# A change to a kernel

A Trainium2 kernel in raw Bass. Each change is traced through the code before it is run; then its result is given, and at the end why.

## The inputs

From the reference program:

~~~python
kernel_name = 'mk_adaln_ffn_d1_seqx_r4_70ee34'
_drawn_inputs = setup_inputs
~~~

## The kernel

This version passes the check below.

~~~python
from contextlib import ExitStack
import concourse.bass as bass
from concourse import mybir
F32 = mybir.dt.float32
F32R = mybir.dt.float32r
I32 = mybir.dt.int32
U32 = mybir.dt.uint32
ALU = mybir.AluOpType
ACT = mybir.ActivationFunctionType
AX = mybir.AxisListType
P = 128
B, C, H = 64, 64, 512
N = B * C
NT = N // P
E, TOPK = 16, 4
NG, GS, TOPG = 4, 4, 2
SCALING = 2.5
I = 256
HK, IK = H // P, I // P
UP = HK * 2 * I
EW = UP + IK * H
NS = 8
NR = (N * TOPK + E * (P - 1)) // P
NRP = NR + NR % 2
RING = 4
BIG = 3.0e38
class Tile:
    def __init__(self, rnd, slot):
        self.rnd, self.slot = rnd, slot
    def __add__(self, d):
        return Tile(self.rnd + (self.slot + d) // RING, (self.slot + d) % RING)
    def done(self, d=0):
        return self.rnd * RING + (self.slot + d)
def tile_at(n):
    return Tile(n // RING, n % RING)
def run_tiles(eng, first, head, rounds, tail, step):
    for n in range(first, first + head):
        step(tile_at(n), n)
    start = first + head
    with eng.Fori(0, rounds) as turn:
        for j in range(RING):
            step(Tile(turn + (start + j) // RING, (start + j) % RING), None)
    for n in range(start + RING * rounds, start + RING * rounds + tail):
        step(tile_at(n), n)
def build(nc, x, itok, fside, cond_w, gate_w, expert_bias, ffn_w, out):
    x_rows = x.rearrange("b c t -> (b c) t")
    h_rows = nc.dram_tensor("h_rows", [N + P, H + E], F32).ap()
    with ExitStack() as ctx:
        def sb(name, shape, dt=F32):
            return ctx.enter_context(nc.sbuf_tensor(name, shape, dt))
        def ps(name):
            return ctx.enter_context(nc.psum_tensor(name, [P, 512], F32))
        def sem(name):
            return ctx.enter_context(nc.semaphore(name))
        ident = sb("ident", [P, P])
        before = sb("before", [P, P])
        ones = sb("ones", [P, P])
        key16 = sb("key16", [P, E])
        iota_lane = sb("iota_lane", [P, P])
        iota_tile = sb("iota_tile", [P, NRP])
        iota_full = sb("iota_full", [P, NT])
        token1 = sb("token1", [P, NT])
        pad_row = sb("pad_row", [P, 1])
        part_no = sb("part_no", [P, 1])
        itok_row = sb("itok_row", [1, B], I32)
        itok8 = sb("itok8", [NS, B], I32)
        subj1h = sb("subj1h", [NS, B])
        fside2 = sb("fside2", [NS, 2 * C])
        bias_tok = sb("bias_tok", [P, NT])
        gate_sb = sb("gate_sb", [P, HK * E])
        ebias = sb("ebias", [P, E])
        raw_w = sb("raw_w", [P, 2 * EW])
        split_w = sb("split_w", [P, 2 * 2 * EW], F32R)
        cond_sb = sb("cond_sb", [P, NS * C])
        x_all = sb("x_all", [P, NT, H])
        cw_ring = sb("cw_ring", [P, RING, P])
        tok_ring = sb("tok_ring", [P, RING, H + E])
        aT = sb("aT", [P, 2, H])
        xT_hi = sb("xT_hi", [P, 2, H], F32R)
        xT_lo = sb("xT_lo", [P, 2, H], F32R)
        silu, hid = aT[:, :, 0:I], aT[:, :, I:2 * I]
        hidT_hi = sb("hidT_hi", [P, 2, I], F32R)
        hidT_lo = sb("hidT_lo", [P, 2, I], F32R)
        y_ring = sb("y_ring", [P, RING, H])
        zeros = y_ring[:].rearrange("p r h -> p (r h)")[:, 0:H + E]
        gidx_s = [sb(f"gidx{s}", [P, 1], U32) for s in range(RING)]
        sidx_s = [sb(f"sidx{s}", [P, 1], U32) for s in range(RING)]
        scores = sb("scores", [P, NT * E])
        passing = [raw_w[:, EW + k * NT * E:EW + (k + 1) * NT * E] for k in range(TOPK + 2)]
        assert (TOPK + 2) * NT * E <= EW and (NR + E + 2) * E <= EW
        biased, t0, chosen = passing[0], passing[1], passing[2:]
        t1 = sb("t1", [P, NT * E])
        mask = sb("mask", [P, NT * E])
        small = [aT[:, k % 2, k // 2 * NT * NG:(k // 2 + 1) * NT * NG] for k in range(6)]
        red = sb("red", [P, NT])
        red2 = sb("red2", [P, NT])
        weights_te = sb("weights_te", [P, NT, E])
        slot_f = sb("slot_f", [P, NT, TOPK])
        slot_i = sb("slot_i", [P, NT * TOPK], I32)
        part_i = sb("part_i", [P, NT * TOPK], I32)
        slot_tile = sb("slot_tile", [P, NT, TOPK])
        slot_lane = sb("slot_lane", [P, NT, TOPK])
        e0 = sb("e0", [P, E])
        e1 = sb("e1", [P, E])
        tiles_e = sb("tiles_e", [P, E])
        used = sb("used", [1, E])
        turn_e = sb("turn_e", [1, E])
        turn_tmp = sb("turn_tmp", [1, E])
        n_used = sb("n_used", [1, 1])
        cmp_te = raw_w[0:1, EW:EW + NR * E]
        cmp_qe = raw_w[0:1, EW + NR * E:EW + (NR + E + 2) * E]
        order_f = sb("order_f", [1, E + 2])
        eid_f = sb("eid_f", [1, NR])
        turn_f = sb("turn_f", [1, NR + 1])
        prep_f = sb("prep_f", [1, NR])
        prep_t = sb("prep_t", [1, NR])
        order = sb("order", [1, E + 2], I32)
        eid = sb("eid", [1, NR], I32)
        turn_i = sb("turn_i", [1, NR + 1], I32)
        woff = sb("woff", [1, NR], I32)
        need = sb("need", [1, NR], I32)
        prep_odd = sb("prep_odd", [1, NR], I32)
        prep = sb("prep", [1, NR], I32)
        lane1h = sb("lane1h", [P, 2, TOPK, P], F32R)
        entry = sb("entry", [P, 2, TOPK, NRP], F32R)
        idx_all = sb("idx_all", [P, NR], U32)
        pad_tmp = sb("pad_tmp", [P, NR])
        psT = [ps(f"psT{i}") for i in range(2)]
        psGU = [ps(f"psGU{i}") for i in range(2)]
        psY = [ps(f"psY{i}") for i in range(2)]
        psH = ps("psH")
        psM = ps("psM")
        consts = sem("consts")
        pool_step = sem("pool_step")
        small_loaded = sem("small_loaded")
        raw_loaded = sem("raw_loaded")
        shared_loaded = sem("shared_loaded")
        hi_split = sem("hi_split")
        split_done = sem("split_done")
        x_in = [sem(f"x_in{s}") for s in range(RING)]
        cond_w_ready = sem("cond_w_ready")
        weights_ready = sem("weights_ready")
        weights_stored = sem("weights_stored")
        xhi_ready = sem("xhi_ready")
        hidhi_ready = sem("hidhi_ready")
        subj_ready = sem("subj_ready")
        bias_ps = sem("bias_ps")
        cond_done = sem("cond_done")
        h_ready = sem("h_ready")
        h_stored = [sem(f"h_stored{s}") for s in range(RING)]
        pads_stored = sem("pads_stored")
        a_xposed = sem("a_xposed")
        a_xT_ready = sem("a_xT_ready")
        logits_done = sem("logits_done")
        scored = sem("scored")
        dve = sem("dve")
        mask_ready = sem("mask_ready")
        prefix_done = sem("prefix_done")
        expert_tab = sem("expert_tab")
        entry_ready = sem("entry_ready")
        table_done = sem("table_done")
        slots_ready = sem("slots_ready")
        h_loaded = [sem(f"h_loaded{s}") for s in range(RING)]
        gathered = [sem(f"gathered{s}") for s in range(RING)]
        out_stored = [sem(f"out_stored{s}") for s in range(RING)]
        scattered = sem("scattered")
        idx_copied = sem("idx_copied")
        pool_clear = sem("pool_clear")
        xposed = sem("xposed")
        xT_ready = sem("xT_ready")
        gu_done = sem("gu_done")
        silu_ready = sem("silu_ready")
        hid_ready = sem("hid_ready")
        hid_xposed = sem("hid_xposed")
        hidT_ready = sem("hidT_ready")
        down_done = sem("down_done")
        y_ready = sem("y_ready")
        SMALL = 8 * 16
        COND = (0, RING, NT // RING - 1, 2)
        SHARED = (0, RING, NT // RING - 2, RING)
        TURNS = (NR - 4) // RING
        ROUTED = (NT, NR - 3 - RING * TURNS, TURNS, 3)
        LAST = NT + NR - 1
        def rows(t, ap):
            return ap[bass.ds(t.done() * P, P), 0:H]
        block = ctx.enter_context(nc.Block())
        @block.sync
        def _(sp):
            sp.dma_start(itok_row[:], itok.unsqueeze(0)).then_inc(small_loaded, 16)
            sp.dma_start(itok8[:], itok.partition_broadcast(NS)).then_inc(small_loaded, 16)
            for half in range(2):
                sp.dma_start(fside2[:, half * C:(half + 1) * C], fside).then_inc(small_loaded, 16)
                sp.dma_start(cond_sb[half * C:(half + 1) * C, :].rearrange("c (n d) -> c n d", d=C),
                             cond_w.rearrange("n c d -> c n d")).then_inc(small_loaded, 16)
            sp.dma_start(gate_sb[:], gate_w).then_inc(small_loaded, 16)
            sp.dma_start(ebias[:], expert_bias.partition_broadcast(P)).then_inc(small_loaded, 16)
            def load_x(t, n):
                if n is None or n >= RING:
                    sp.wait_ge(x_in[t.slot], t.rnd * 16)
                sp.dma_start(x_all[:, bass.ds(t.done(), 1), :].rearrange("p o h -> p (o h)"),
                             rows(t, x_rows)).then_inc(x_in[t.slot], 16)
            for n in range(RING):
                load_x(tile_at(n), n)
            def cond_step(t, n):
                if n is None or n + RING < NT:
                    load_x(t + RING, None if n is None else n + RING)
                elif n + RING == NT:
                    sp.dma_start(raw_w[:, 0:EW], ffn_w[E]).then_inc(shared_loaded, 16)
                sp.wait_ge(h_ready, t.done(1))
                sp.dma_start(rows(t, h_rows), tok_ring[:, t.slot, 0:H]).then_inc(h_stored[t.slot], 16)
            run_tiles(sp, 0, RING, NT // RING - 2, RING, cond_step)
            for s in range(RING):
                sp.wait_ge(h_stored[s], 16 * (NT // RING))
            def load_h(t):
                sp.dma_start(tok_ring[:, t.slot, 0:H], rows(t, h_rows)).then_inc(h_loaded[t.slot], 16)
            sp.wait_ge(a_xposed, NT)
            for n in range(RING - 1):
                load_h(tile_at(n))
            def shared_step(t, n):
                if n is None or n + 3 < NT:
                    if n is None or n > 0:
                        sp.wait_ge(xposed, t.done())
                    load_h(t + 3)
                sp.wait_ge(y_ready, t.done(1))
                sp.dma_start(rows(t, out), y_ring[:, t.slot, :]).then_inc(out_stored[t.slot], 16)
            run_tiles(sp, *SHARED, shared_step)
        @block.gpsimd
        def _(pool):
            count = [0]
            def link(ins):
                count[0] += 1
                ins.then_inc(pool_step, 1)
                pool.wait_ge(pool_step, count[0])
            link(pool.memset(cw_ring[:], 0.0))
            link(pool.memset(zeros, 0.0))
            link(pool.memset(ident[:], 0.0))
            link(pool.memset(ones[:], 1.0))
            link(pool.affine_select(out=ident[:], in_=ident[:], compare_op=ALU.not_equal, fill=1.0,
                                    base=0, pattern=[[-1, P]], channel_multiplier=1))
            link(pool.affine_select(out=before[:], in_=ones[:], compare_op=ALU.is_gt, fill=0.0,
                                    base=0, pattern=[[1, P]], channel_multiplier=-1))
            def iota(t, step, base, per_partition):
                link(pool.iota(t[:], [[step, t.shape[1]]], base=base, channel_multiplier=per_partition,
                               allow_small_or_imprecise_dtypes=True))
            iota(key16, -1, E, 0)
            iota(iota_lane, 1, 0, 0)
            iota(iota_tile, 1, 0, 0)
            iota(iota_full, P, 0, 0)
            iota(token1, P, 1, 1)
            iota(pad_row, 0, N + 1, 1)
            iota(part_no, 0, 0, 1)
            pool.sem_inc(consts, 1)
            pool.dma_start(h_rows[N:N + P, :], zeros).then_inc(pads_stored, 16)
            pool.dma_start(out[N:N + P, :], zeros[:, 0:H]).then_inc(pads_stored, 16)
            pool.wait_ge(small_loaded, SMALL)
            def cond_step(t, n):
                for half in range(2):
                    subject = pool.value_load(itok_row[0:1, bass.ds(t.done() * 2 + half, 1)],
                                              min_val=0, max_val=NS - 1)
                    if half == 0 and (n is None or n >= RING):
                        pool.wait_ge(cond_done, t.done(1 - RING))
                        pool.sem_inc(pool_clear, 1)
                    a, b = half * C, half * C + C
                    pool.tensor_copy(cw_ring[a:b, t.slot, a:b],
                                     cond_sb[a:b, bass.ds(subject * C, C)]).then_inc(cond_w_ready, 1)
            run_tiles(pool, COND[0], COND[1], COND[2], 0, cond_step)
            def split(raw, high, low, turn):
                pool.tensor_copy(high, raw).then_inc(hi_split, 1)
                pool.wait_ge(hi_split, turn + 1)
                pool.tensor_tensor(low, raw, high.bitcast(F32), ALU.subtract).then_inc(split_done, 1)
            def slot_of(turn_mod):
                raw = raw_w[:, bass.ds(turn_mod * EW, EW)]
                return (raw, split_w[:, bass.ds(turn_mod * (2 * EW), EW)],
                        split_w[:, bass.ds(turn_mod * (2 * EW) + EW, EW)])
            def load_raw(turn, turn_mod):
                expert = pool.value_load(order[0:1, bass.ds(turn, 1)], min_val=0, max_val=E - 1)
                pool.dma_start(raw_w[:, bass.ds(turn_mod * EW, EW)],
                               ffn_w[bass.ds(expert, 1), :, :].rearrange("o p w -> (o p) w")
                               ).then_inc(raw_loaded, 16)
            pool.wait_ge(cond_w_ready, 2 * NT)
            pool.wait_ge(shared_loaded, 16)
            split(*slot_of(0), 0)
            pool.wait_ge(expert_tab, 1)
            load_raw(1, 1)
            pool.wait_ge(raw_loaded, 16)
            split(*slot_of(1), 1)
            pool.wait_ge(split_done, 2)
            load_raw(2, 0)
            pool.wait_ge(weights_ready, 1)
            pool.dma_start(h_rows[0:N, H:H + E].rearrange("(c p) e -> p c e", p=P), weights_te[:]
                           ).then_inc(weights_stored, 16)
            pool.wait_ge(weights_stored, 16)
            pool.wait_ge(slots_ready, 1)
            pool.wait_ge(pads_stored, 32)
            for s in range(RING):
                pool.wait_ge(h_stored[s], 16 * (NT // RING))
                pool.wait_ge(out_stored[s], 16 * (NT // RING))
            def copy_idx(dst, t, nth):
                pool.tensor_copy(dst[:], idx_all[:, bass.ds(t.done(-NT), 1)]).then_inc(idx_copied, 1)
                pool.wait_ge(idx_copied, nth)
            def gather(t, nth):
                copy_idx(gidx_s[t.slot], t, nth)
                pool.sem_inc(pool_clear, 1)
                pool.indirect_dma_start(tok_ring[:, t.slot, :], None, h_rows[:, :],
                                        bass.IndirectOffsetOnAxis(gidx_s[t.slot][:], 0)
                                        ).then_inc(gathered[t.slot], 16)
            def scatter(t, n, nth):
                copy_idx(sidx_s[t.slot], t, nth)
                pool.wait_ge(y_ready, t.done(1))
                if n != NT:
                    pool.wait_ge(scattered, t.done(-NT) * 16)
                pool.sem_inc(pool_clear, 1)
                pool.indirect_dma_start(out[:, :], bass.IndirectOffsetOnAxis(sidx_s[t.slot][:], 0),
                                        y_ring[:, t.slot, :], None, compute_op=ALU.add
                                        ).then_inc(scattered, 16)
            pool.wait_ge(xposed, NT)
            for n in range(3):
                gather(tile_at(NT + n), n + 1)
            def routed_step(t, n):
                r = t.done(-NT)
                if n is None or n + 3 <= LAST:
                    if n != NT:
                        pool.wait_ge(hid_ready, t.done())
                    gather(t + 3, r * 2 + (4 if n == NT else 3))
                    nth = r * 2 + 4
                else:
                    nth = 2 * (NR - 3) + 3 + (n - (LAST - 2))
                if n != NT:
                    scatter(t + -1, None if n is None else n - 1, nth)
                turn = pool.value_load(prep[0:1, bass.ds(r, 1)], min_val=0, max_val=E)
                with pool.If(turn):
                    pool.wait_ge(down_done, t.done())
                    odd = pool.value_load(prep_odd[0:1, bass.ds(r, 1)], min_val=0, max_val=1)
                    pool.wait_ge(raw_loaded, turn * 16)
                    pool.sem_inc(pool_clear, 1)
                    split(*slot_of(odd), turn)
                    pool.wait_ge(split_done, turn + 1)
                    pool.sem_inc(pool_clear, 1)
                    load_raw(turn + 1, 1 - odd)
            run_tiles(pool, *ROUTED, routed_step)
            scatter(tile_at(LAST), LAST, 2 * NR)
            pool.wait_ge(scattered, 16 * NR)
        @block.scalar
        def _(act):
            def cond_step(t, n):
                if n is None or 1 <= n <= NT:
                    act.wait_ge(a_xposed, t.done())
                    if n is None or n >= 3:
                        act.wait_ge(logits_done, t.done(-2))
                    act.activation(aT[:, (t.slot + 1) % 2, :], psT[(t.slot + 1) % 2][:], ACT.Copy
                                   ).then_inc(a_xT_ready, 1)
                if n is None or n >= 2:
                    act.wait_ge(logits_done, t.done(-1))
                    act.activation(scores[:, bass.ds(t.done(-2) * E, E)], psGU[t.slot % 2][:, 0:E],
                                   ACT.Sigmoid).then_inc(scored, 1)
            run_tiles(act, *COND, cond_step)
            def copy_xT(t, n):
                act.wait_ge(xposed, t.done(1))
                if n is None or n >= 2:
                    act.wait_ge(gu_done, t.done(-1))
                act.activation(xT_hi[:, t.slot % 2, :], psT[t.slot % 2][:], ACT.Copy).then_inc(xhi_ready, 1)
            def copy_hidT(t, n):
                act.wait_ge(hid_xposed, t.done(1))
                if n is None or n >= 2:
                    act.wait_ge(down_done, t.done(-1))
                act.activation(hidT_hi[:, t.slot % 2, :], psH[:, 0:I], ACT.Copy).then_inc(hidhi_ready, 1)
            def ffn(run, last):
                first = run[0]
                def step(t, n):
                    if n != first:
                        copy_hidT(t + -1, None if n is None else n - 1)
                    if n is None or n < last:
                        copy_xT(t + 1, None if n is None else n + 1)
                    act.wait_ge(gu_done, t.done(1))
                    if n is None or n >= 2:
                        act.wait_ge(hid_ready, t.done(-1))
                    act.activation(silu[:, t.slot % 2, :], psGU[t.slot % 2][:, 0:I], ACT.Silu
                                   ).then_inc(silu_ready, 1)
                copy_xT(tile_at(first), first)
                run_tiles(act, *run, step)
                copy_hidT(tile_at(last), last)
            ffn(SHARED, NT - 1)
            ffn(ROUTED, LAST)
        @block.tensor
        def _(pe):
            pe.wait_ge(consts, 1)
            pe.wait_ge(small_loaded, SMALL)
            pe.wait_ge(subj_ready, 1)
            subj = subj1h[:, :].rearrange("n (c two) -> n two c", two=2)
            for half in range(2):
                mm = pe.matmul(psH[:, half * NT:(half + 1) * NT], fside2[:], subj[:, half, :],
                               start=True, stop=True)
            mm.then_inc(bias_ps, 1)
            def transposes(dst, src, parts):
                for k in range(parts):
                    mm = pe.transpose(dst[:, k * P:(k + 1) * P], src[:, k * P:(k + 1) * P], ident[:])
                return mm
            def cond_step(t, n):
                if n is None or n < NT:
                    pe.wait_ge(x_in[t.slot], (t.rnd + 1) * 16)
                    pe.wait_ge(cond_w_ready, t.done(1) * 2)
                    if n is None or n >= 2:
                        pe.wait_ge(h_ready, t.done(-1))
                    pe.matmul(psY[t.slot % 2][:], cw_ring[:, t.slot, :],
                              x_all[:, bass.ds(t.done(), 1), :].rearrange("p o h -> p (o h)"),
                              start=True, stop=True).then_inc(cond_done, 1)
                if n is None or 1 <= n <= NT:
                    u = t + -1
                    pe.wait_ge(h_ready, t.done())
                    if n is None or n >= 3:
                        pe.wait_ge(a_xT_ready, t.done(-2))
                    transposes(psT[u.slot % 2], tok_ring[:, u.slot, 0:H], HK).then_inc(a_xposed, 1)
                if n is None or n >= 2:
                    pe.wait_ge(a_xT_ready, t.done(-1))
                    if n is None or n >= 4:
                        pe.wait_ge(scored, t.done(-3))
                    for k in range(HK):
                        mm = pe.matmul(psGU[t.slot % 2][:, 0:E], aT[:, t.slot % 2, k * P:(k + 1) * P],
                                       gate_sb[:, k * E:(k + 1) * E], start=(k == 0), stop=(k == HK - 1))
                    mm.then_inc(logits_done, 1)
            run_tiles(pe, *COND, cond_step)
            pe.wait_ge(scored, NT)
            pe.wait_ge(mask_ready, 1)
            pe.matmul(psH[:], before[:], mask[:], start=True, stop=True)
            pe.matmul(psM[:], ones[:], mask[:], start=True, stop=True).then_inc(prefix_done, 1)
            pe.wait_ge(split_done, 1)
            def xpose(t, n, routed):
                if routed:
                    pe.wait_ge(gathered[t.slot], (t.rnd - (NT // RING - 1)) * 16)
                else:
                    pe.wait_ge(h_loaded[t.slot], (t.rnd + 1) * 16)
                if n is None or n >= 2:
                    pe.wait_ge(xT_ready, t.done(-1))
                transposes(psT[t.slot % 2], tok_ring[:, t.slot, 0:H], HK).then_inc(xposed, 1)
            def xpose_hid(t, n):
                pe.wait_ge(hid_ready, t.done(1))
                if n is None or n >= 1:
                    pe.wait_ge(hidT_ready, t.done())
                transposes(psH, hid[:, t.slot % 2, :], IK).then_inc(hid_xposed, 1)
            def weights(t, routed):
                if not routed:
                    return lambda col: split_w[:, col:col + H]
                at = pe.value_load(woff[0:1, bass.ds(t.done(-NT), 1)], min_val=0, max_val=2 * EW)
                return lambda col: split_w[:, bass.ds(at + col, H)]
            def split_product(dst, high, low, slot, parts, w, col):
                for k in range(parts):
                    c = slice(k * P, (k + 1) * P)
                    for a, at in ((high, 0), (high, EW), (low, 0)):
                        mm = pe.matmul(dst, a[:, slot, c], w(at + col + k * H), start=(k == 0 and a is high and at == 0),
                                       stop=(k == parts - 1 and a is low))
                return mm
            def gate_up(t, n, w, needed):
                if needed is not None:
                    pe.wait_ge(split_done, needed)
                pe.wait_ge(xT_ready, t.done(1))
                if n is None or n >= 2:
                    pe.wait_ge(hid_ready, t.done(-1))
                split_product(psGU[t.slot % 2][:], xT_hi, xT_lo, t.slot % 2, HK, w, 0).then_inc(gu_done, 1)
            def down(t, n, w):
                pe.wait_ge(hidT_ready, t.done(1))
                if n is None or n >= 2:
                    pe.wait_ge(y_ready, t.done(-1))
                split_product(psY[t.slot % 2][:], hidT_hi, hidT_lo, t.slot % 2, IK, w, UP).then_inc(down_done, 1)
            def fill_slots(t, n):
                pe.wait_ge(entry_ready, t.done(1))
                for k in range(TOPK):
                    mm = pe.matmul(psM[:, 0:NRP], lane1h[:, t.slot % 2, k, :], entry[:, t.slot % 2, k, :],
                                   start=(n == 0 and k == 0), stop=(n == NT - 1 and k == TOPK - 1),
                                   skip_group_check=True)
                mm.then_inc(table_done, 1)
            def ffn(run, last, routed):
                first = run[0]
                def step(t, n):
                    prev = None if n is None else n - 1
                    w = weights(t, routed)
                    needed = None
                    if routed:
                        needed = pe.value_load(need[0:1, bass.ds(t.done(-NT), 1)], min_val=1, max_val=E + 1)
                    w_prev = weights(t + -1, routed) if n != first else None
                    if n != first:
                        xpose_hid(t + -1, prev)
                    if n is None or n < last:
                        xpose(t + 1, None if n is None else n + 1, routed)
                    gate_up(t, n, w, needed)
                    if n != first:
                        down(t + -1, prev, w_prev)
                        if not routed:
                            fill_slots(t + -1, prev)
                xpose(tile_at(first), first, routed)
                run_tiles(pe, *run, step)
                w = weights(tile_at(last), routed)
                xpose_hid(tile_at(last), last)
                down(tile_at(last), last, w)
                if not routed:
                    fill_slots(tile_at(last), last)
            ffn(SHARED, NT - 1, False)
            pe.wait_ge(expert_tab, 1)
            ffn(ROUTED, LAST, True)
        @block.vector
        def _(v):
            count = [0]
            def link(ins):
                count[0] += 1
                ins.then_inc(dve, 1)
                v.wait_ge(dve, count[0])
            def tt(o, a, b, op):
                link(v.tensor_tensor(o, a, b, op))
            v.wait_ge(consts, 1)
            v.wait_ge(small_loaded, SMALL)
            v.tensor_scalar(subj1h[:], itok8[:], part_no[0:NS, 0:1], None, ALU.is_equal).then_inc(subj_ready, 1)
            v.wait_ge(bias_ps, 1)
            for half in range(2):
                a, b = half * C, half * C + C
                link(v.tensor_copy(bias_tok[a:b, :], psH[a:b, half * NT:(half + 1) * NT]))
            def cond_step(t, n):
                v.wait_ge(cond_done, t.done(1))
                if n is None or n >= RING:
                    v.wait_ge(h_stored[t.slot], t.rnd * 16)
                    v.wait_ge(a_xposed, t.done(1 - RING))
                v.tensor_scalar(tok_ring[:, t.slot, 0:H], psY[t.slot % 2][:], bias_tok[:, bass.ds(t.done(), 1)],
                                None, ALU.add).then_inc(h_ready, 1)
            run_tiles(v, COND[0], COND[1], COND[2], 0, cond_step)
            def per_chunk(ap, n):
                return ap.rearrange("p (c n) -> p c n", n=n)
            def spread(ap, n):
                return ap.unsqueeze(2).to_broadcast([P, ap.shape[1], n])
            def over_chunks(ap):
                return ap.unsqueeze(1).to_broadcast([P, NT, ap.shape[1]])
            def pick(onehot, values, n, keys, again):
                val, one, tmp = per_chunk(values, n), per_chunk(onehot, n), per_chunk(t1[:, 0:NT * n], n)
                link(v.tensor_reduce(red[:], val, AX.X, ALU.max))
                tt(tmp, val, spread(red[:], n), ALU.is_equal)
                tt(tmp, tmp, over_chunks(keys), ALU.mult)
                link(v.tensor_reduce(red2[:], tmp, AX.X, ALU.max))
                tt(one, tmp, spread(red2[:], n), ALU.is_equal)
                if again:
                    link(v.scalar_tensor_tensor(out=values, in0=onehot, scalar=-BIG, in1=values,
                                                op0=ALU.mult, op1=ALU.add))
            v.wait_ge(scored, NT)
            tt(per_chunk(biased[:], E), per_chunk(scores[:], E), over_chunks(ebias[:]), ALU.add)
            four = biased[:, :].rearrange("p (g j) -> p j g", j=GS)
            hi1, lo1, hi2, lo2, s4, s5 = small
            tt(hi1, four[:, 0, :], four[:, 1, :], ALU.max)
            tt(lo1, four[:, 0, :], four[:, 1, :], ALU.min)
            tt(hi2, four[:, 2, :], four[:, 3, :], ALU.max)
            tt(lo2, four[:, 2, :], four[:, 3, :], ALU.min)
            tt(s4, hi1, hi2, ALU.max)
            tt(s5, hi1, hi2, ALU.min)
            tt(lo1, lo1, lo2, ALU.max)
            tt(s5, s5, lo1, ALU.max)
            tt(s4, s4, s5, ALU.add)
            pick(hi1, s4, NG, key16[:, E - NG:E], True)
            pick(hi2, s4, NG, key16[:, E - NG:E], False)
            tt(hi1, hi1, hi2, ALU.add)
            link(v.tensor_scalar(hi1, hi1, -1.0, BIG, ALU.add, ALU.mult))
            by_group = biased[:, :].rearrange("p (g j) -> p g j", j=GS)
            tt(by_group, by_group, spread(hi1, GS), ALU.add)
            for k in range(TOPK):
                pick(chosen[k][:], biased[:], E, key16[:], k < TOPK - 1)
            tt(mask[:], chosen[0][:], chosen[1][:], ALU.add)
            tt(t0[:], chosen[2][:], chosen[3][:], ALU.add)
            v.tensor_tensor(mask[:], mask[:], t0[:], ALU.add).then_inc(mask_ready, 1)
            v.wait_ge(mask_ready, 1)
            by_token = weights_te[:].rearrange("p c e -> p (c e)")
            tt(by_token, mask[:], scores[:], ALU.mult)
            link(v.tensor_reduce(red[:], weights_te[:], AX.X, ALU.add))
            link(v.tensor_scalar(red[:], red[:], 1e-20, None, ALU.add))
            link(v.reciprocal(red[:], red[:]))
            tt(weights_te[:], weights_te[:], spread(red[:], E), ALU.mult)
            v.tensor_scalar(by_token, by_token, SCALING, None, ALU.mult).then_inc(weights_ready, 1)
            v.wait_ge(prefix_done, 1)
            link(v.tensor_copy(t0[:], psM[:]))
            src, dst = t0, t1
            d = 1
            while d < NT:
                v.tensor_copy(dst[:, 0:d * E], src[:, 0:d * E])
                tt(dst[:, d * E:], src[:, d * E:], src[:, 0:(NT - d) * E], ALU.add)
                src, dst = dst, src
                d *= 2
            total = src[:, (NT - 1) * E:NT * E]
            steps = biased[:, :].rearrange("p (e j) -> p e j", j=NT)
            tt(steps, spread(total, NT), iota_full[:].unsqueeze(1).to_broadcast([P, E, NT]), ALU.is_gt)
            link(v.tensor_reduce(tiles_e[:], steps, AX.X, ALU.add))
            es, ed = tiles_e, e0
            d = 1
            while d < E:
                v.tensor_copy(ed[:, 0:d], es[:, 0:d])
                tt(ed[:, d:], es[:, d:], es[:, 0:E - d], ALU.add)
                es, ed = ed, (e1 if ed is e0 else e0)
                d *= 2
            ends = es
            starts = e0 if ends is e1 else e1
            tt(starts[:], ends[:], tiles_e[:], ALU.subtract)
            link(v.tensor_scalar(starts[:], starts[:], float(P), None, ALU.mult))
            link(v.tensor_tensor(dst[:], src[:], psM[:], ALU.subtract))
            tt(dst[:], dst[:], psH[:], ALU.add)
            tt(per_chunk(dst[:], E), per_chunk(dst[:], E), over_chunks(starts[:]), ALU.add)
            for k in range(TOPK):
                tt(src[:], chosen[k][:], dst[:], ALU.mult)
                link(v.tensor_reduce(slot_f[:, :, k], per_chunk(src[:], E), AX.X, ALU.add))
            link(v.tensor_copy(slot_i[:], slot_f[:].rearrange("p c k -> p (c k)")))
            link(v.tensor_scalar(part_i[:], slot_i[:], P.bit_length() - 1, None, ALU.logical_shift_right))
            link(v.tensor_copy(slot_tile[:].rearrange("p c k -> p (c k)"), part_i[:]))
            link(v.tensor_scalar(part_i[:], slot_i[:], P - 1, None, ALU.bitwise_and))
            link(v.tensor_copy(slot_lane[:].rearrange("p c k -> p (c k)"), part_i[:]))
            link(v.tensor_scalar(used[:], tiles_e[0:1, :], 0.0, None, ALU.is_gt))
            link(v.tensor_reduce(n_used[:], used[:], AX.X, ALU.add))
            qs, qd = used, turn_e
            d = 1
            while d < E:
                v.tensor_copy(qd[:, 0:d], qs[:, 0:d])
                tt(qd[:, d:], qs[:, d:], qs[:, 0:E - d], ALU.add)
                qs, qd = qd, (turn_tmp if qd is turn_e else turn_e)
                d *= 2
            tt(qd[:], qs[:], used[:], ALU.mult)
            expert_no = iota_tile[0:1, 0:E]
            qe = cmp_qe[:, :].rearrange("p (q e) -> p q e", e=E)
            tt(qe, iota_tile[0:1, 0:E + 2].unsqueeze(2).to_broadcast([1, E + 2, E]),
               qd[:].unsqueeze(1).to_broadcast([1, E + 2, E]), ALU.is_equal)
            tt(qe, qe, expert_no.unsqueeze(1).to_broadcast([1, E + 2, E]), ALU.mult)
            link(v.tensor_reduce(order_f[:, 1:E + 2], qe[:, 1:E + 2, :], AX.X, ALU.add))
            link(v.memset(order_f[:, 0:1], 0.0))
            link(v.tensor_copy(order[:], order_f[:]))
            te = cmp_te[:, :].rearrange("p (r e) -> p r e", e=E)
            tt(te, iota_tile[0:1, 0:NR].unsqueeze(2).to_broadcast([1, NR, E]),
               ends[0:1, :].unsqueeze(1).to_broadcast([1, NR, E]), ALU.is_ge)
            link(v.tensor_reduce(eid_f[:], te, AX.X, ALU.add))
            link(v.tensor_scalar(eid[:], eid_f[:], float(E - 1), None, ALU.min))
            tt(te, te, used[:].unsqueeze(1).to_broadcast([1, NR, E]), ALU.mult)
            link(v.memset(turn_f[:, 0:1], 0.0))
            link(v.tensor_reduce(turn_f[:, 1:NR + 1], te, AX.X, ALU.add))
            link(v.tensor_scalar(turn_f[:, 1:NR + 1], turn_f[:, 1:NR + 1], 1.0, n_used[:, 0:1], ALU.add, ALU.min))
            link(v.tensor_copy(turn_i[:], turn_f[:]))
            link(v.tensor_scalar(need[:], turn_f[:, 1:NR + 1], 1.0, None, ALU.add))
            link(v.tensor_scalar(turn_i[:], turn_i[:], 1, None, ALU.bitwise_and))
            link(v.tensor_scalar(woff[:], turn_i[:, 1:NR + 1], float(2 * EW), None, ALU.mult))
            tt(prep_t[:], turn_f[:, 1:NR + 1], turn_f[:, 0:NR], ALU.not_equal)
            link(v.tensor_scalar(prep_f[:], turn_f[:, 1:NR + 1], n_used[:, 0:1], None, ALU.is_lt))
            tt(prep_t[:], prep_t[:], prep_f[:], ALU.mult)
            link(v.tensor_scalar(prep_f[:], turn_f[:, 1:NR + 1], 1.0, None, ALU.add))
            tt(prep_t[:], prep_t[:], prep_f[:], ALU.mult)
            link(v.tensor_copy(prep[:], prep_t[:]))
            v.tensor_scalar(prep_odd[:], prep[:], 1, None, ALU.bitwise_and).then_inc(expert_tab, 1)
            def split_x(t):
                v.wait_ge(xhi_ready, t.done(1))
                v.tensor_tensor(xT_lo[:, t.slot % 2, :], psT[t.slot % 2][:], xT_hi[:, t.slot % 2, :].bitcast(F32),
                                ALU.subtract).then_inc(xT_ready, 1)
            def split_hid(t):
                v.wait_ge(hidhi_ready, t.done(1))
                v.tensor_tensor(hidT_lo[:, t.slot % 2, :], psH[:, 0:I], hidT_hi[:, t.slot % 2, :].bitcast(F32),
                                ALU.subtract).then_inc(hidT_ready, 1)
            def mix(t, n, expert):
                v.wait_ge(silu_ready, t.done(1))
                if n is None or n >= 2:
                    v.wait_ge(hid_xposed, t.done(-1))
                half = t.slot % 2
                gate, up = silu[:, half, :], psGU[half][:, I:2 * I]
                if expert is None:
                    ins = v.tensor_tensor(hid[:, half, :], gate, up, ALU.mult)
                else:
                    ins = v.scalar_tensor_tensor(out=hid[:, half, :], in0=gate,
                                                 scalar=tok_ring[:, t.slot, bass.ds(expert + H, 1)],
                                                 in1=up, op0=ALU.mult, op1=ALU.mult)
                ins.then_inc(hid_ready, 1)
            def finish(t, n, routed):
                v.wait_ge(down_done, t.done(1))
                if routed:
                    if n is None or n >= NT + RING:
                        v.wait_ge(scattered, t.done(1 - RING - NT) * 16)
                    else:
                        v.wait_ge(out_stored[t.slot], 16 * (NT // RING))
                    v.tensor_copy(y_ring[:, t.slot, :], psY[t.slot % 2][:]).then_inc(y_ready, 1)
                else:
                    if n is None or n >= RING:
                        v.wait_ge(out_stored[t.slot], t.rnd * 16)
                    elif n < 2:
                        v.wait_ge(pads_stored, 32)
                    v.tensor_tensor(y_ring[:, t.slot, :], psY[t.slot % 2][:],
                                    x_all[:, bass.ds(t.done(), 1), :].rearrange("p o h -> p (o h)"),
                                    ALU.add).then_inc(y_ready, 1)
            def make_entries(t, n):
                c = t.done()
                if n is None or n >= 2:
                    v.wait_ge(table_done, t.done(-1))
                half = t.slot % 2
                lanes = slot_lane[:, bass.ds(c, 1), :].rearrange("p o k -> p (o k)")
                v.tensor_tensor(lane1h[:, half], iota_lane[:].unsqueeze(1).to_broadcast([P, TOPK, P]),
                                lanes.unsqueeze(2).to_broadcast([P, TOPK, P]), ALU.is_equal)
                for k in range(TOPK):
                    ins = v.tensor_scalar(entry[:, half, k, :], iota_tile[:],
                                          slot_tile[:, bass.ds(c, 1), k:k + 1].rearrange("p o k -> p (o k)"),
                                          token1[:, bass.ds(c, 1)], ALU.is_equal, ALU.mult)
                ins.then_inc(entry_ready, 1)
            def ffn(run, last, routed):
                first = run[0]
                def step(t, n):
                    expert = None
                    if routed:
                        expert = v.value_load(eid[0:1, bass.ds(t.done(-NT), 1)], min_val=0, max_val=E - 1)
                    if n != first:
                        split_hid(t + -1)
                    if n is None or n < last:
                        split_x(t + 1)
                    mix(t, n, expert)
                    if n != first:
                        finish(t + -1, None if n is None else n - 1, routed)
                    if not routed:
                        make_entries(t, n)
                split_x(tile_at(first))
                run_tiles(v, *run, step)
                split_hid(tile_at(last))
                finish(tile_at(last), last, routed)
            ffn(SHARED, NT - 1, False)
            v.wait_ge(table_done, NT)
            link(v.tensor_scalar(pad_tmp[:], psM[:, 0:NR], 0.0, pad_row[:, 0:1], ALU.is_equal, ALU.mult))
            v.scalar_tensor_tensor(out=idx_all[:], in0=psM[:, 0:NR], scalar=-1.0, in1=pad_tmp[:],
                                   op0=ALU.add, op1=ALU.add).then_inc(slots_ready, 1)
            ffn(ROUTED, LAST, True)
def kernel(x, itok_B_0_7, fside_8xS_0, L0_cond_weights, L0_ffn_gate_weight, L0_ffn_expert_bias,
           L0_ffn_gate_proj, L0_ffn_up_proj, L0_ffn_down_proj, L0_ffn_shared_gate, L0_ffn_shared_up,
           L0_ffn_shared_down):
    import numpy as np
    import concourse.bacc as bacc
    from concourse.bass_utils import run_bass_kernel_spmd as run
    def columns(w):
        e, n, k = w.shape
        return w.transpose(0, 2, 1).reshape(e, k // P, P, n).transpose(0, 2, 1, 3)
    gate = np.concatenate([L0_ffn_gate_proj, np.asarray(L0_ffn_shared_gate)[None]])
    up = np.concatenate([L0_ffn_up_proj, np.asarray(L0_ffn_shared_up)[None]])
    down = np.concatenate([L0_ffn_down_proj, np.asarray(L0_ffn_shared_down)[None]])
    ffn_w = np.concatenate([np.concatenate([columns(gate), columns(up)], axis=3).reshape(E + 1, P, UP),
                            columns(down).reshape(E + 1, P, IK * H)], axis=2)
    arrays = {
        "x": np.ascontiguousarray(x),
        "itok": np.ascontiguousarray(itok_B_0_7),
        "fside": np.ascontiguousarray(fside_8xS_0),
        "cond_w": np.ascontiguousarray(L0_cond_weights),
        "gate_w": np.ascontiguousarray(columns(np.asarray(L0_ffn_gate_weight)[None])[0].reshape(P, HK * E)),
        "expert_bias": np.ascontiguousarray(L0_ffn_expert_bias),
        "ffn_w": np.ascontiguousarray(ffn_w),
    }
    nc = bacc.Bacc("TRN2", target_bir_lowering=False, num_devices=1)
    args = [nc.dram_tensor(n, a.shape, mybir.dt.from_np(a.dtype), kind="ExternalInput").ap()
            for n, a in arrays.items()]
    out = nc.dram_tensor("out", [N + P, H], F32, kind="ExternalOutput").ap()
    build(nc, *args, out)
    r = run(nc, [arrays], core_ids=[0])
    return r.results[0]["out"][:N].reshape(B, C, H)
~~~

## The check

Each version is built for the chip and then run in the instruction-level simulator with its race detector on. The run must end, and the outputs must be finite and agree with the reference within bounds. A version can fail by a data race, a semaphore race, a deadlock, NaN or inf, wrong values, a read of memory that it has not written, or a refusal by the build. The simulator fills memory that was never written with NaN and refuses most reads of bytes that still belong to an earlier tile. The race detector takes semaphore waits and drains, with what follows from them, as order. Queue order serves between TensorE's matmuls and transposes, except in the row-tile case below; on another engine it does not order a compute instruction's write after an earlier compute instruction's read, whatever the distance. It also counts as data races, when nothing orders them, two engines on one PSUM bank and 32-partition quadrant, reads included; two matmuls from different row tiles of one tiling mode into one bank and quadrant; and two Pool instructions in which different Q7 cores both read or both write the same 16 partitions, the cores being counted from each operand's start partition. A wait on an engine's compute instruction covers its earlier compute instructions. Most reads of SBUF or PSUM bytes last written under another tensor's name are refused, padding included.

## Change 1, to the kernel above

~~~diff
--- before.py
+++ after.py
@@ -135,7 +135,7 @@
         small_loaded = sem("small_loaded")
         raw_loaded = sem("raw_loaded")
         shared_loaded = sem("shared_loaded")
-        hi_split = sem("hi_split")
+        high_ready = sem("high_ready")
         split_done = sem("split_done")
         x_in = [sem(f"x_in{s}") for s in range(RING)]
         cond_w_ready = sem("cond_w_ready")
@@ -181,6 +181,9 @@
         TURNS = (NR - 4) // RING
         ROUTED = (NT, NR - 3 - RING * TURNS, TURNS, 3)
         LAST = NT + NR - 1
+        def split_slot(parity):
+            return (raw_w[:, bass.ds(parity * EW, EW)], split_w[:, bass.ds(parity * (2 * EW), EW)],
+                    split_w[:, bass.ds(parity * (2 * EW) + EW, EW)])
         def rows(t, ap):
             return ap[bass.ds(t.done() * P, P), 0:H]
         block = ctx.enter_context(nc.Block())
@@ -264,27 +267,23 @@
                     pool.tensor_copy(cw_ring[a:b, t.slot, a:b],
                                      cond_sb[a:b, bass.ds(subject * C, C)]).then_inc(cond_w_ready, 1)
             run_tiles(pool, COND[0], COND[1], COND[2], 0, cond_step)
-            def split(raw, high, low, turn):
-                pool.tensor_copy(high, raw).then_inc(hi_split, 1)
-                pool.wait_ge(hi_split, turn + 1)
+            def split_low(parity, turn):
+                raw, high, low = split_slot(parity)
+                pool.wait_ge(high_ready, turn + 1)
+                pool.sem_inc(pool_clear, 1)
                 pool.tensor_tensor(low, raw, high.bitcast(F32), ALU.subtract).then_inc(split_done, 1)
-            def slot_of(turn_mod):
-                raw = raw_w[:, bass.ds(turn_mod * EW, EW)]
-                return (raw, split_w[:, bass.ds(turn_mod * (2 * EW), EW)],
-                        split_w[:, bass.ds(turn_mod * (2 * EW) + EW, EW)])
             def load_raw(turn, turn_mod):
                 expert = pool.value_load(order[0:1, bass.ds(turn, 1)], min_val=0, max_val=E - 1)
                 pool.dma_start(raw_w[:, bass.ds(turn_mod * EW, EW)],
                                ffn_w[bass.ds(expert, 1), :, :].rearrange("o p w -> (o p) w")
                                ).then_inc(raw_loaded, 16)
             pool.wait_ge(cond_w_ready, 2 * NT)
-            pool.wait_ge(shared_loaded, 16)
-            split(*slot_of(0), 0)
+            split_low(0, 0)
             pool.wait_ge(expert_tab, 1)
             load_raw(1, 1)
+            split_low(1, 1)
             pool.wait_ge(raw_loaded, 16)
-            split(*slot_of(1), 1)
-            pool.wait_ge(split_done, 2)
+            pool.wait_ge(split_done, 1)
             load_raw(2, 0)
             pool.wait_ge(weights_ready, 1)
             pool.dma_start(h_rows[0:N, H:H + E].rearrange("(c p) e -> p c e", p=P), weights_te[:]
@@ -327,13 +326,13 @@
                     nth = 2 * (NR - 3) + 3 + (n - (LAST - 2))
                 if n != NT:
                     scatter(t + -1, None if n is None else n - 1, nth)
+                if n != NT:
+                    next_weights(r + -1)
+            def next_weights(r):
                 turn = pool.value_load(prep[0:1, bass.ds(r, 1)], min_val=0, max_val=E)
                 with pool.If(turn):
-                    pool.wait_ge(down_done, t.done())
                     odd = pool.value_load(prep_odd[0:1, bass.ds(r, 1)], min_val=0, max_val=1)
-                    pool.wait_ge(raw_loaded, turn * 16)
-                    pool.sem_inc(pool_clear, 1)
-                    split(*slot_of(odd), turn)
+                    split_low(odd, turn)
                     pool.wait_ge(split_done, turn + 1)
                     pool.sem_inc(pool_clear, 1)
                     load_raw(turn + 1, 1 - odd)
@@ -364,7 +363,17 @@
                 if n is None or n >= 2:
                     act.wait_ge(down_done, t.done(-1))
                 act.activation(hidT_hi[:, t.slot % 2, :], psH[:, 0:I], ACT.Copy).then_inc(hidhi_ready, 1)
-            def ffn(run, last):
+            def split_high(parity):
+                raw, high, low = split_slot(parity)
+                act.activation(high, raw, ACT.Copy).then_inc(high_ready, 1)
+            def next_weights(t):
+                turn = act.value_load(prep[0:1, bass.ds(t.done(-NT), 1)], min_val=0, max_val=E)
+                with act.If(turn):
+                    odd = act.value_load(prep_odd[0:1, bass.ds(t.done(-NT), 1)], min_val=0, max_val=1)
+                    act.wait_ge(raw_loaded, turn * 16)
+                    act.wait_ge(down_done, t.done())
+                    split_high(odd)
+            def ffn(run, last, routed):
                 first = run[0]
                 def step(t, n):
                     if n != first:
@@ -376,11 +385,19 @@
                         act.wait_ge(hid_ready, t.done(-1))
                     act.activation(silu[:, t.slot % 2, :], psGU[t.slot % 2][:, 0:I], ACT.Silu
                                    ).then_inc(silu_ready, 1)
+                    if routed:
+                        next_weights(t)
+                    elif n == first:
+                        act.wait_ge(raw_loaded, 16)
+                        split_high(1)
                 copy_xT(tile_at(first), first)
                 run_tiles(act, *run, step)
                 copy_hidT(tile_at(last), last)
-            ffn(SHARED, NT - 1)
-            ffn(ROUTED, LAST)
+            act.wait_ge(shared_loaded, 16)
+            split_high(0)
+            ffn(SHARED, NT - 1, False)
+            act.wait_ge(expert_tab, 1)
+            ffn(ROUTED, LAST, True)
         @block.tensor
         def _(pe):
             pe.wait_ge(consts, 1)
~~~

### Trace

1. The hunks, in order.
- Semaphore `hi_split` is renamed `high_ready`.
- New helper `split_slot(parity)`: the same slices of `raw_w` and `split_w` as the old `slot_of`.
- Pool: `split` becomes `split_low`, which waits `high_ready >= turn + 1` and does only the subtract. The `shared_loaded` wait goes. `split_low(1, 1)` comes before `wait_ge(raw_loaded, 16)`. The wait before `load_raw(2, 0)` goes from `split_done, 2` to `split_done, 1`.
- Pool `routed_step`: the weight preparation moves to `next_weights(r + -1)`, one step later, without the `down_done` and `raw_loaded` waits.
- ScalarE: new `split_high` (Copy of `raw` into `high`, increments `high_ready`) and `next_weights(t)`. `split_high(0)` comes before the shared loop, `split_high(1)` in shared step 0, and a wait on `expert_tab` before the routed loop.

2. Constants. N = 4096, NT = 32, UP = 2048, EW = 3072, NR = (16384 + 2032) // 128 = 143, LAST = 174. `raw_w` slot 0 is columns 0..3071, slot 1 is 3072..6143 and doubles as `passing`, `cmp_te`, `cmp_qe`.

3. Legality of `split_high`. An activation Copy from F32 SBUF to F32R SBUF, 3072 elements per partition. The Trainium skill, in "ScalarE: Activation LUTs", gives a free size of up to 64K for SBUF. The register offset `odd * EW` is a `bass.ds` slice of the kind ScalarE uses on `scores`. Nothing printed here points to a refusal.

4. Turn 0. ScalarE waits `shared_loaded, 16`, copies slot 0, `high_ready` = 1. Pool waits `high_ready >= 1`, reads raw and high, `split_done` = 1. The DMA into raw slot 0 is ordered before Pool's read through that chain, so the removed Pool wait is covered. PE waits `split_done, 1` before the shared loop.

5. Turn 1, and a possible cycle. Pool waits `expert_tab, 1`, so VectorE is done with slot 1 as scratch; `load_raw(1, 1)` brings `raw_loaded` to 16. ScalarE in shared step 0 runs `copy_xT(1)`, the Silu of tile 0, then `act.wait_ge(raw_loaded, 16)` and `split_high(1)`. That needs `expert_tab`, which VectorE raises before its own shared loop and which depends on `scored` and `prefix_done` only. `copy_xT(0)` needs `xposed >= 1` from PE, `xT_ready` comes from VectorE after `expert_tab`. None of these waits on ScalarE's `split_high(1)`. Pool blocks on `high_ready >= 2` before the `weights_te` store, which only the routed phase needs. No cycle. `high_ready >= 2` also orders Pool's read of raw slot 1 after its DMA.

6. `load_raw(2, 0)` against the readers of raw slot 0. The readers are ScalarE's `split_high(0)` and Pool's `split_low(0, 0)`. `split_done >= 1` can be met first only by `split_low(0, 0)`, whose completion follows `high_ready >= 1`. The overwrite is ordered after both. The threshold 1 is reached by the first increment on one engine. The added `wait_ge(raw_loaded, 16)` keeps the two loads from sharing the count, so `raw_loaded` 16 means load 1 and 32 means load 2. This closes for slot 0.

7. What the lowered wait drops: completion of `split_low(1, 1)` is no longer known to Pool at this point. It reads raw slot 1 and high slot 1, and writes low slot 1. Who touches those next?
- PE reads `split_w` slot 1 in routed tile r = 0 after `need[0]` = turn 1 + 1 = 2, `pe.wait_ge(split_done, needed)`. Ordered.
- raw slot 1 is overwritten by `load_raw(3, 1)` in `next_weights` with turn 2, odd 0, after `pool.wait_ge(split_done, 3)`. The check states that a wait on an engine's compute instruction covers its earlier compute instructions. Ordered.
- high slot 1 is rewritten at turn 3 by ScalarE after `raw_loaded >= 48`, which follows `split_done >= 3`. Ordered.
If only one expert is used, no later turn exists and nothing rewrites them.

8. Routed turn 2. `prep[0]` = (turn 1 != 0) × (1 < n_used) × 2 = 2, `prep_odd` = 0. ScalarE at t = 32 waits `raw_loaded >= 32` and `down_done >= 32`: down of tile 31 is complete, and it is the last PE reader of `split_w` slot 0, after every shared `gate_up`. It writes high slot 0; `high_ready` = 3. Pool's earlier read of high slot 0 in `split_low(0, 0)` precedes `load_raw(2, 0)`, hence `raw_loaded` 32. Pool's write of low slot 0 follows `high_ready >= 3`, which carries `down_done >= 32`. The removed Pool waits are both inherited through `high_ready`.

9. General turn k + 1, flagged at r0, the first tile of turn k. ScalarE waits `down_done >= t.done()` = down of tile r0 − 1, the last user of parity (k − 1) = parity (k + 1). `raw_loaded >= 16(k + 1)` needs `load_raw(k + 1)`, issued in Pool's `next_weights` for the first tile of turn k − 1, call it rp ≤ r0 − 1, at Pool step rp + 1 ≤ r0. Pool step r0 first waits `hid_ready >= t.done()` (mix of r0 − 1) and, in `scatter(r0 − 1)`, `y_ready` for tile r0 − 1. `finish(r0 − 1)` sits in VectorE step r0, after `mix(r0)`, which needs the Silu of r0. ScalarE issues that Silu before `next_weights(t)`. `down(r0 − 1)` needs `copy_hidT(r0 − 1)`, also earlier in ScalarE step r0. The load is therefore reachable while ScalarE is blocked.

10. The other direction: is the split ready when PE needs it? Turn k + 1 starts at tile r1 ≥ r0 + 1, and `gate_up(r1)` waits `split_done >= need[r1]` = k + 2. That increment is `split_low(odd, k + 1)`, now in Pool step r0 + 1, placed after `scatter(t + -1)` = scatter of tile r0. That scatter runs `pool.wait_ge(y_ready, t.done(1))` for tile r0, so it needs `finish(r0)`, which waits `down_done` for r0. On PE, `down(r0)` is issued in step r0 + 1 after `gate_up(r0 + 1)`.
- If r1 ≥ r0 + 2: `gate_up(r0 + 1)` needs only k + 1; `down(r0)`, `mix(r0 + 1)`, `finish(r0)`, scatter and `split_low` follow. No block.
- If r1 = r0 + 1, an expert holding exactly one tile: `gate_up(r0 + 1)` waits on `split_low`, behind `scatter(r0)`, behind `finish(r0)`, behind `down(r0)`, behind `gate_up(r0 + 1)`. A cycle. In the earlier code the split stood in step r0, behind `scatter(r0 − 1)` only.

11. Does such an expert occur? It needs 1 to 128 assignments of 16384, for a used expert other than the last used one. The mean is 1024, 8 tiles. The definition of `setup_inputs` is not printed, so the routing spread is unknown. The line `_drawn_inputs = setup_inputs` keeps the drawn inputs under a second name, which suggests that `setup_inputs` is then redefined to alter them; how is not shown.

12. The tail. `next_weights(r + -1)` covers r = 0..141; `prep[142]` is nonzero only if turn < n_used at the final tile, but a later used expert would need a tile beyond 142, so it is 0. ScalarE and Pool counts of `high_ready` agree. `next_weights` is defined before `run_tiles` calls the step. Pool's reads of `prep` follow its `expert_tab` wait, ScalarE's follow the new one.

13. Weighing. No unordered access was found; the riskiest, `load_raw(2, 0)` over raw slot 0, is closed by `split_done, 1`. The one fault is the cycle of step 10, certain on every schedule once a non-final expert owns a single tile, and absent otherwise. With evenly drawn routing the run ends correctly. With inputs altered to skew the routing, as step 11 makes plausible, a sparse expert is likely and PE stalls at `gate_up`. The forecast leans to the deadlock, with a pass close behind.

Verdict before the run: it deadlocks (chance of passing: 45 in 100).

### Result

The version deadlocked.

~~~text
DeadlockException: Deadlock detected!
simulate(): machine quiescent with 5 timeline(s) still parked — deadlock:
  Core 0: PL waits for DVE, DVE waits for ACT, ACT waits for PE, PE waits for PL.
  The program has branches, so an instruction said to be still to come may never run.
  Core 0: PL is stuck at I-1230 (RegisterAlu, just before kernel.py:312): y_ready (Sem159) is 128 and must be >= 129. DVE I-5654 (TensorCopy, kernel.py:689) adds 1 on each pass of its loop, and DVE is stuck in that loop at I-5677; 7 more instructions would add to it.
  Core 0: DVE is stuck at I-5677 (EventSemaphore, just before kernel.py:678): silu_ready (Sem154) is 129 and must be >= 130. ACT I-2255 (Activation, kernel.py:386) adds 1 on each pass of its loop, and ACT is stuck in that loop at I-2312; 6 more instructions would add to it.
  Core 0: ACT is stuck at I-2312 (EventSemaphore, just before kernel.py:386): gu_done (Sem153) is 129 and must be >= 130. PE I-3920 (Matmult, kernel.py:466) adds 1 on each pass of its loop, and PE is stuck in that loop at I-4002; 6 more instructions would add to it.
  Core 0: PE is stuck at I-4002 (RegisterAlu, just before kernel.py:466): split_done (Sem106) is 8 and must be >= 9. PL I-1144 (TensorTensor, kernel.py:274) adds 1 on each pass of its loop, and PL is stuck in that loop at I-1230; 6 more instructions would add to it.
  Core 0: SP is stuck at I-5862 (EventSemaphore, just after kernel.py:228): barrier_Pool_Activation_PE_DVE_SP_release (Sem97) is 0 and must be >= 1. PL I-5865 (EventSemaphore) would add 4, but comes 191 instructions after I-1230, where PL is stuck.
~~~

## Trying a fix

Step 10 found it. Tile 128 alone holds turn 7: Pool wants `y_ready` 129 inside `scatter`, while PE at tile 129 wants `split_done` 9, the increment behind that scatter. `next_weights(r + -1)` must precede the scatter, keeping its deferred step and ScalarE's share.

~~~diff
--- before.py
+++ after.py
@@ -326,7 +326,6 @@
                     nth = 2 * (NR - 3) + 3 + (n - (LAST - 2))
                 if n != NT:
+                    next_weights(r + -1)
                     scatter(t + -1, None if n is None else n - 1, nth)
-                if n != NT:
-                    next_weights(r + -1)
             def next_weights(r):
                 turn = pool.value_load(prep[0:1, bass.ds(r, 1)], min_val=0, max_val=E)
~~~

In Pool step r0 + 1 the split now waits only for `hid_ready` of tile r0 and `high_ready`, which needs `down(r0 - 1)`; neither needs `gate_up(r0 + 1)`. The previous load is issued by step r0. The `idx_copied` order of gather and scatter is unchanged. The scatter now follows the split, but nothing before the split needs that scatter. The remaining risk is a race that the deadlock hid; a pass is likely. Chance of passing: 89 in 100.

The patched version passed the check.

The pass confirms that the move cures the cycle and that no race or further deadlock was hidden in this check; the patched version was not run on a chip. It gives up the overlap of a tile's scatter with the split behind it. Step r0 behind `scatter(r0 - 1)`, as in the passing kernel, is another place. The forecast's "waits only for" is false: `gather` also waits on `idx_copied`, and `high_ready` also needs `raw_loaded`.

## Why change 1 failed

The rule comes from the code: the split that tile r0 + 1 needs must not stand behind a wait on the output of tile r0. The passing kernel has the same scatter wait, but split in step r0, behind the scatter of r0 − 1.

A chip would hang on these inputs too (not run): the Trainium skill, "Debugging Trainium Hangs", names unsatisfiable semaphore waits as a cause of hangs.

The trace in hindsight. Step 10 decided it and holds. It closed the cycle through `down(r0)`, which is also blocked; the message closes it earlier, through the Silu of tile r0 + 1.

Step 5, "depends on `scored` and `prefix_done` only", is false: VectorE also waits on `consts`, `small_loaded`, `bias_ps`, `cond_done`, `h_stored`, `a_xposed` and `mask_ready`. Step 6, "The added `wait_ge(raw_loaded, 16)`", is false: the line stands in the passing kernel.

Steps 11 and 13 rested on the unprinted `setup_inputs` and a guess at skewed routing; the semaphore values settle that a one-tile expert occurs. Step 13's pass under even routing is not run. The trace named no second fault, and the patched version showed none.

To carry over. When a producer is moved one loop step later on its engine, list every wait now ahead of it and test whether any depends on its own consumer. Where run lengths come from data, as tiles per expert do here, run the case of length one.
